# A change to a kernel

A Trainium2 kernel in raw Bass for eight cores. Each change is traced through the code before it is run; then its result is given, and at the end why.

## The inputs

From the reference program:

~~~python
kernel_name = 'mk_macaron_d1_jaxref_1024_bb3f45'
def setup_inputs(seed: int = 0):
    np.random.seed(seed)
    _w = jnp.asarray
    def _L0_attn_setup():
        import jax, jax.numpy as jnp
        import numpy as np
        B, S, E, H = (4, 4096, 1024, 16)
        D = E // H
        def _xavier(key, out_f, in_f):
            lim = float(np.sqrt(6.0 / (in_f + out_f)))
            return jax.random.uniform(key, (out_f, in_f), jnp.float32, -lim, lim)
        def _feature_map(t):
            return jax.nn.elu(t) + 1.0
        key = jax.random.key(seed)
        ks = jax.random.split(key, 9)
        x = jax.random.normal(ks[0], (B, S, E), jnp.float32)
        Wq = _xavier(ks[1], E, E)
        Wk = _xavier(ks[2], E, E)
        Wv = _xavier(ks[3], E, E)
        Wo = _xavier(ks[4], E, E)
        bq = jnp.zeros((E,), jnp.float32)
        bk = jnp.zeros((E,), jnp.float32)
        bv = jnp.zeros((E,), jnp.float32)
        bo = jnp.zeros((E,), jnp.float32)
        return {'x': x, 'Wq': Wq, 'bq': bq, 'Wk': Wk, 'bk': bk, 'Wv': Wv, 'bv': bv, 'Wo': Wo, 'bo': bo}
    _L0_attn_in = _L0_attn_setup()
    def _L0_ffn_setup():
        import jax, jax.numpy as jnp
        import numpy as np
        DIM = 1024
        MOE_HID = 512
        SHARED_HID = 2048
        N_EXPERTS = 16
        TOP_K = 2
        NORM_TOPK_PROB = True
        key = jax.random.key(seed)
        ks = jax.random.split(key, 9)
        s = 0.02
        x = jax.random.normal(ks[0], (2, 1024, DIM), dtype=jnp.float32)
        Wg = jax.random.normal(ks[1], (N_EXPERTS, DIM), dtype=jnp.float32) * s
        We_gate = jax.random.normal(ks[2], (N_EXPERTS, MOE_HID, DIM), dtype=jnp.float32) * s
        We_up = jax.random.normal(ks[3], (N_EXPERTS, MOE_HID, DIM), dtype=jnp.float32) * s
        We_down = jax.random.normal(ks[4], (N_EXPERTS, DIM, MOE_HID), dtype=jnp.float32) * s
        Ws_gate = jax.random.normal(ks[5], (SHARED_HID, DIM), dtype=jnp.float32) * s
        Ws_up = jax.random.normal(ks[6], (SHARED_HID, DIM), dtype=jnp.float32) * s
        Ws_down = jax.random.normal(ks[7], (DIM, SHARED_HID), dtype=jnp.float32) * s
        Wsg = jax.random.normal(ks[8], (1, DIM), dtype=jnp.float32) * s
        return {'x': x, 'Wg': Wg, 'We_gate': We_gate, 'We_up': We_up, 'We_down': We_down, 'Ws_gate': Ws_gate, 'Ws_up': Ws_up, 'Ws_down': Ws_down, 'Wsg': Wsg}
    _L0_ffn_in = _L0_ffn_setup()
    _d = {
        "L0_attn_x": _L0_attn_in["x"],
        "L0_attn_Wq": _L0_attn_in["Wq"],
        "L0_attn_bq": _L0_attn_in["bq"],
        "L0_attn_Wk": _L0_attn_in["Wk"],
        "L0_attn_bk": _L0_attn_in["bk"],
        "L0_attn_Wv": _L0_attn_in["Wv"],
        "L0_attn_bv": _L0_attn_in["bv"],
        "L0_attn_Wo": _L0_attn_in["Wo"],
        "L0_attn_bo": _L0_attn_in["bo"],
        "L0_ffn_Wg": _L0_ffn_in["Wg"],
        "L0_ffn_We_gate": _L0_ffn_in["We_gate"],
        "L0_ffn_We_up": _L0_ffn_in["We_up"],
        "L0_ffn_We_down": _L0_ffn_in["We_down"],
        "L0_ffn_Ws_gate": _L0_ffn_in["Ws_gate"],
        "L0_ffn_Ws_up": _L0_ffn_in["Ws_up"],
        "L0_ffn_Ws_down": _L0_ffn_in["Ws_down"],
        "L0_ffn_Wsg": _L0_ffn_in["Wsg"],
    }
    _x0 = _d["L0_attn_x"]
    _d["L0_attn_x"] = jax.random.normal(jax.random.fold_in(jax.random.key(seed), 1), (8, 2048, 1024), dtype=_x0.dtype)
    del _x0
    return _d
~~~

## The kernel

This version passes the check below. Parts that the changes do not touch are left out, as marked.

~~~python
import numpy as np
from contextlib import ExitStack
import concourse.bass as bass
import concourse.mybir as mybir
from concourse.bass_utils import run_bass_kernel_spmd
F32 = mybir.dt.float32
BF16 = mybir.dt.bfloat16
I32 = mybir.dt.int32
AF = mybir.ActivationFunctionType
ALU = mybir.AluOpType
AX = mybir.AxisListType
D = 1024
T = 2048
NTT = T // 128
NC = D // 128
NEXP = 16
HID = 512
SHID = 2048
NSTR = 3
NR = 47
PER = 16
SLOTS = NSTR * PER
LN_EPS = 1e-5
Z_EPS = 1e-6
FFN1, FFN2 = 0, 1
NYP = (4, 8)
LN_F1, LN_AT, LN_F2 = 0, 1, 2
LN_GROUPS = ([(0, 2), (2, 4), (4, 8), (8, 12), (12, 16)], [(t, t + 2) for t in range(0, 16, 2)],
             [(t, t + 4) for t in range(0, 16, 4)])
LN_G0 = (0, 5, 13)
SCRATCH = 4096
class Plan:
    def __init__(self, lead, tail):
# ... lines 34 to 41 left out
        self.S = {(u[1], u[2]): n for n, u in enumerate(self.units) if u[0] == "S"}
        self.R = {u[1]: n for n, u in enumerate(self.units) if u[0] == "R"}
        self.first = {self.S[7, b]: self.S[6, b] for b in range(4)} if len(tail) == 8 else {}
        self.G0, self.D0, self.A0, self.hslot, self.cons = [], [], [], [], []
        g = d = a = i = 0
        for n, u in enumerate(self.units):
# ... lines 48 to 56 left out
            elif n not in self.first.values():
                self.cons += [("add", a + o + 1) for o in range(8)]
                d += 8
                a += 8
        if len(tail) == 8:
            for n, u in enumerate(self.units):
                if u[0] == "S" and u[1] >= 6:
# ... lines 64 to 69 left out
P = [Plan("SSSS SSSS SS RRSRRSRRR SRSRRSRRSRRR SRSRRSRRSRRR SRRSRRRSRRRSRRRR SRRSRRRSRRRSRRRR",
# ... lines 71 to 73 left out
NU = len(P[0].units)
N_G = P[0].n_g
N_D = P[0].n_d
COMBINE = [
# ... lines 78 to 82 left out
SCALE = {(P[1].S[7, 1], 0): [0, 1], (P[1].S[7, 1], 1): [2, 3], (P[1].S[6, 2], 0): [4, 5], (P[1].S[6, 2], 1): [6, 7],
         (P[1].S[7, 2], 0): [8, 9], (P[1].S[7, 2], 1): [10], (P[1].S[6, 3], 0): [11], (P[1].S[6, 3], 1): [12, 13],
         (P[1].S[7, 3], 0): [14, 15]}
AUX = {
    FFN1: {(P[0].S[0, b], 0): [("lg", b)] for b in range(4)},
    FFN2: {(P[1].S[0, 0], 0): [("ln", 10)], (P[1].S[0, 0], 1): [("ln", 11)], (P[1].S[0, 0], 2): [("lg", 2)],
           **{(P[1].S[0, 1], j): [("ln", 12 + j)] for j in range(4)},
           (P[1].S[0, 2], 0): [("lg", 3)]},
}
for _b in range(3):
    for _j in range(4):
        AUX[FFN1].setdefault((P[0].S[0, _b], _j), []).append(("ln", 4 * _b + 4 + _j))
for _f in (FFN1, FFN2):
    AUX[_f][P[_f].S[1, 0], 3] = [("rank", 0)]
    AUX[_f][P[_f].S[1, 3], 1] = [("idx", 0)]
LG_UNIT = {FFN1: {P[0].S[0, b]: b for b in range(4)}, FFN2: {P[1].S[0, 0]: 2, P[1].S[0, 2]: 3}}
def build():
    nc = bass.Bass("TRN2", target_bir_lowering=False, dynamic_dma_scratch_size=SCRATCH)
    x_in = nc.dram_tensor("x_in", [T, D], F32, kind="ExternalInput")
    Wa = nc.dram_tensor("Wa", [4, 128, NC * D], F32, kind="ExternalInput")
    bq_c = nc.dram_tensor("bq_c", [128, NC], F32, kind="ExternalInput")
    b_r = nc.dram_tensor("b_r", [3, D], F32, kind="ExternalInput")
    wg_c = nc.dram_tensor("wg_c", [128, NC * 17], F32, kind="ExternalInput")
    We = [nc.dram_tensor(f"We{c}", [NEXP * 128, 4096], F32, kind="ExternalInput") for c in range(3)]
    Ws = nc.dram_tensor("Ws", [8 * 128, 6144], F32, kind="ExternalInput")
    out = nc.dram_tensor("out", [T, D], F32, kind="ExternalOutput")
    xnd = nc.dram_tensor("xnd", [T, D], BF16)
    ypair = nc.dram_tensor("ypair", [2 * T, D], F32)
    Wd = nc.dram_tensor("Wd", [NEXP * 128, 4096], BF16)
    with ExitStack() as ctx:
        top = [(nc.sbuf_base + 31) // 32 * 32]
        def sb(name, shape, dtype, at=None):
            n = int(np.prod(shape[1:])) * (2 if dtype == BF16 else 4)
            off = top[0] if at is None else at
            if at is None:
                top[0] = off + (n + 31) // 32 * 32
            return nc.alloc_sbuf_tensor_at(name, shape, dtype, offset=off)
        def sem(name):
            return ctx.enter_context(nc.semaphore(name))
        x_sb = sb("x_sb", [128, NTT, D], F32)
        xnT = sb("xnT", [128, NC, T], BF16)
        o_w3 = top[0]
        wst = [sb(f"wst{s}", [128, 3, 4096], BF16) for s in range(NSTR)]
        o_sl = top[0]
# ... lines 127 to 141 left out
        ones = sb("ones", [128, 128], BF16)
        wg = sb("wg", [128, NC, 17], BF16)
        tri = sb("tri", [128, 16, 16], BF16)
        c16 = sb("c16", [128, 16], F32)
        io48 = sb("io48", [128, 48], F32)
        io128 = sb("io128", [128, 128], BF16)
        tp1 = sb("tp1", [128, 16], F32)
        pcol = sb("pcol", [128, 1], F32)
        eps = sb("eps", [128, 1], F32)
        neg1 = sb("neg1", [128, 1], F32)
        bqs = sb("bqs", [128, NC], F32)
        wts = sb("wts", [128, 3, NTT], F32)
        thz = sb("thz", [128, NTT], F32)
        thd = sb("thd", [128, NTT], F32)
        dm = sb("dm", [128, NTT], F32)
        gat = sb("gat", [128, SLOTS], I32)
        sca = sb("sca", [128, SLOTS], I32)
        wli = sb("wli", [128, SLOTS], I32)
        bst = sb("bst", [128, 4, 12], F32)
        mv = sb("mv", [128, NTT, 2], F32)
        sd = sb("sd", [128, NTT], F32)
        rs = sb("rs", [128, NTT], F32)
        nb = sb("nb", [128, NTT], F32)
        den = sb("den", [128, 2, 16], F32)
        KVb = sb("KVb", [128, 8, 130], BF16)
        ksum = sb("ksum", [128, 8], F32)
        vadd = sb("vadd", [128, 8, 64], F32, o_sg)
        L17 = sb("L17", [128, NTT, 17], F32)
        o_w2 = o_w3 + 2 * 24576
        slab1 = sb("slab1", [128, 3, 2048], BF16, o_w2)
        hTx = sb("hTx", [128, 2, 2, 512], BF16, o_xg + 8192)
        xn = [sb(f"xn{j}", [128, D], BF16, o_y + 2048 * j) for j in range(8)]
        yp = [sb(f"yp{j}", [128, 2, D], F32, at) for j, at in enumerate(
            (o_xg, o_w2 + 16384, o_w3, o_w3 + 8192, o_w3 + 16384, o_w3 + 24576,
             o_w3 + 32768, o_w3 + 40960))]
        wo = sb("wo", [128, NC, D], BF16, o_w3)
        wq = sb("wq", [128, NC, D], BF16, o_w3 + 16384)
        wv = sb("wv", [128, NC, D], BF16, o_w3 + 32768)
        wk = sb("wk", [128, NC, D], BF16, o_w3 + 49152)
        bk2 = sb("bk2", [2, D], BF16, o_y + 8192)
        bvr = sb("bvr", [128, 16, 64], BF16, o_y + 10240)
        Vp = [sb(f"Vp{j}", [128, 16, 65], BF16, o_sl + 4096 + 2080 * j) for j in range(2)]
        Ks = sb("Ks", [128, 2, D], BF16, o_hts)
        ek = sb("ek", [128, 2, 512], BF16, o_sg)
        eq = sb("eq", [128, 2, 512], BF16, o_hts)
        rq = sb("rq", [128, 2, 512], BF16, o_hts + 2048)
        Ob = sb("Ob", [128, 16, 64], BF16, o_sg)
        QT = [sb("QT0", [128, NC, 512], BF16, o_xg), sb("QT1", [128, NC, 512], BF16, o_w2 + 16384)]
        OT = sb("OT", [128, 2, NC, 128], BF16, o_w2 + 12288)
        bor = sb("bor", [128, D], BF16, o_h)
        Aoh = sb("Aoh", [128, 32, 128], BF16, o_y)
        Bf = sb("Bf", [128, 32, 3, 48], BF16, o_y + 8192)
        gt1 = sb("gt1", [128, 16, 16], F32, o_y + 17408)
        gt2 = sb("gt2", [128, 16, 16], F32, o_y + 18432)
        cmp = sb("cmp", [128, 48, 16], BF16, o_y + 17408)
        oh1 = sb("oh1", [128, 16, 16], F32, o_y + 19456)
        oh2 = sb("oh2", [128, 16, 16], F32, o_y + 20480)
        M = sb("M", [128, 16, 16], BF16, o_y + 21504)
        ixs = sb("ixs", [128, 3, 48], F32, o_y + 22016)
        gv = sb("gv", [128, 4, 16], F32, o_y + 22592)
        gs = sb("gs", [128, 3, 32], F32, o_y + 22848)
        gj = sb("gj", [128, 3, 48], F32, o_y + 23232)
        pb = [ctx.enter_context(nc.psum_tensor(f"pb{i}", [128, 512], F32)) for i in range(8)]
        pT6 = pb[6][:, :].bitcast(BF16)
        pT7 = pb[7][:, :].bitcast(BF16)
        s_x = [sem(f"x_loaded{t}") for t in range(NTT)]
        s_c = sem("bq_loaded")
        s_wg = sem("wg_loaded")
        s_x1 = [sem(f"xn1_stored{j}") for j in range(8)]
        s_x2 = [sem(f"xn2_stored{j}") for j in range(6)]
        s_w = [[sem(f"w{s}{c}_loaded") for c in range(3)] for s in range(NSTR)]
        s_sl = [sem(f"slab_loaded{c}") for c in range(3)]
        s_sl1 = [sem(f"slab1_loaded{c}") for c in range(3)]
        s_ga = [sem(f"rows_gathered{j}") for j in range(4)]
        s_sc = [sem(f"y_scattered{j}") for j in range(3)]
        s_yp = [sem(f"ypair_loaded{j}") for j in range(8)]
        s_wa = [sem(f"attn_w_loaded{j}") for j in range(4)]
        s_bk = [sem("k_bias_loaded"), sem("v_bias_loaded")]
        s_bo = sem("o_bias_loaded")
        s_wd = [sem(f"down_w_copied{j}") for j in range(2)]
        s_out = [sem(f"out_stored{j}") for j in range(2)]
        p_set = sem("pool_consts")
        p_at = sem("attn_rows_set")
        p_xg = sem("rows_zeroed")
        p_bo = sem("o_bias_added")
        p_mx = sem("pair_summed")
        a_mx = sem("pair_scaled")
        e_ln = sem("xn_transposed")
        e_lg = sem("logits_done")
        e_rk = sem("ranks_done")
        e_ix = sem("slots_inverted")
        e_x = sem("rows_transposed")
        e_g = sem("gate_mm")
        e_u = sem("up_mm")
        e_h = sem("h_transposed")
        e_d = sem("down_mm")
        e_k = sem("k_mm")
        e_v = sem("v_mm")
        e_kv = sem("kv_mm")
        e_q = sem("q_mm")
        e_nm = sem("num_mm")
        e_ot = sem("o_transposed")
# ... lines 244 to 264 left out
        d_h = sem("h_done")
        d_ht = sem("hT_copied")
        d_ad = sem("x_plus_shared")
        d_c0 = sem("x_plus_first")
        d_cb = sem("x_plus_second")
        d_k = sem("k_features")
        d_kb = sem("kv_block_steps")
        d_ks = sem("k_sums")
        d_va = sem("v_bias_terms")
        d_q = sem("q_features")
        d_den = sem("den_steps")
        d_o = sem("o_scaled")
        d_at = sem("x_plus_attn")
        block = ctx.enter_context(nc.Block())
        NGATE = 50
        G_M, G_TH, G_WL, G_W, G_AB, G_IX = 12, 13, 25, 36, 43, 50
        CONSTS = 14
        def xcol(kc, t0, n):
            return xnT[:, kc, t0:t0 + n]
        def lg_ap(bank, b):
            return pb[bank][:, b * 68:(b + 1) * 68]
        def lg_bank(f, b):
            return (6, 0, 7, 7)[b] if f == FFN2 else 7
        def of_stream(j):
            return len(range(j, NR, NSTR))
        def sw(f, k):
            return 16 * (f * of_stream(k % NSTR) + k // NSTR + 1)
        def sl_count(f, g):
            return 16 * (f * 7 + (1 if g == 0 else g))
        def yp_count(f, t):
            return t // 4 + 1 if f == FFN1 else (4 if t % 8 < 4 else 0) + t // 8 + 1
        def slot(l, t):
            return t % (8, 4, 6)[l]
        def xnd_stored(e, f):
            for j, sm in enumerate((s_x1, s_x2)[f]):
                e.wait_ge(sm, 16 * len(range(j, NTT, (8, 6)[f])))
        def ln_bank(i):
            return pb[2 + i][:, :].bitcast(BF16) if i < 4 else pT6
        def ln_group(l, t):
            return [b for b, g in enumerate(LN_GROUPS[l]) if g[0] <= t < g[1]][0]
        def slab_of(f, g):
            return slab1 if g == 1 or (f == FFN2 and g == 7) else slab
        def hid(f, n, hc):
            j = P[f].hslot[n]
            return hTs[:, j, hc, :] if j < 2 else hTx[:, j - 2, hc, :]
        @block.tensor
        def _(e):
            def ln_tile(l, t):
                i = l * NTT + t
                e.wait_ge(a_xn, i + 1)
                if i > 4:
                    e.wait_ge(a_ln, i)
                pt = ln_bank(i)
                for kc in range(NC):
                    m = e.transpose(pt[:, kc * 128:(kc + 1) * 128], xn[slot(l, t)][:, kc * 128:(kc + 1) * 128],
                                    ident[:, :])
                m.then_inc(e_ln, 1)
            def logits(f, b):
                l = LN_F1 if f == FFN1 else LN_F2
                e.wait_ge(a_ln, l * NTT + 4 * b + 4)
                e.wait_ge(d_lc, f * 4 + b)
                bank = lg_bank(f, b)
                for t in range(4 * b, 4 * b + 4):
                    for kc in range(NC):
                        m = e.matmul(pb[bank][:, t * 17:(t + 1) * 17], xcol(kc, t * 128, 128), wg[:, kc, :],
                                     start=(kc == 0), stop=(kc == NC - 1))
                m.then_inc(e_lg, 1)
            def rank(f):
                e.wait_ge(d_g, f * NGATE + G_M)
                e.wait_ge(d_lc, f * 4 + 4)
                e.matmul(pb[7][:, 0:256], upper[:, :], M[:, :, :].rearrange("p t e -> p (t e)"),
                         start=True, stop=False, skip_group_check=True)
                for t in range(NTT):
                    m = e.matmul(pb[7][:, (t + 1) * 16:272], ones[:, :],
                                 bass.AP(M, t * 16, [[256, 128], [0, NTT - t], [1, 16]]),
                                 start=False, stop=(t == NTT - 1), skip_group_check=True)
                m.then_inc(e_rk, 1)
            def invert(f):
                e.wait_ge(d_g, f * NGATE + G_AB)
                for kt in range(32):
                    n = 96 if kt < 16 else 144
                    m = e.matmul(pb[7][:, 0:n], Aoh[:, kt, :],
                                 Bf[:, kt, :, :].rearrange("p a j -> p (a j)")[:, 0:n],
                                 start=(kt == 0), stop=(kt == 31), skip_group_check=True)
                m.then_inc(e_ix, 1)
            def aux(f, n, j):
                for kind, a in AUX[f].get((n, j), []):
                    if kind == "ln":
                        ln_tile(LN_F1 if f == FFN1 else LN_F2, a)
                    elif kind == "lg":
                        logits(f, a)
                    elif kind == "rank":
                        rank(f)
                    else:
                        invert(f)
            def rows_T(f, n):
                for k in P[f].rows.get(n, []):
                    if k == 0:
                        e.wait_ge(a_ln, (NTT if f == FFN1 else 3 * NTT))
                    e.wait_ge(a_xt, f * NR + k)
                    e.wait_ge(s_ga[k % 3], 16 * (f * of_stream(k % 3) + k // 3 + 1))
                    for kc in range(NC):
                        m = e.transpose(pT6[:, kc * 128:(kc + 1) * 128], xg[k % 3][:, kc * 128:(kc + 1) * 128],
                                        ident[:, :])
                    m.then_inc(e_x, 1)
            def h_T(f, n):
                if n and P[f].units[n - 1][0] == "R":
                    k = P[f].units[n - 1][1]
                    e.wait_ge(d_h, f * N_G + P[f].G0[n - 1] + 1)
                    e.wait_ge(d_ht, f * NR + k)
                    if k == 0:
                        e.wait_ge(d_g, f * NGATE + 44)
                    for kc in range(4):
                        m = e.transpose(pT7[:, kc * 128:(kc + 1) * 128], h_r[:, kc * 128:(kc + 1) * 128],
                                        ident[:, :])
                    m.then_inc(e_h, 1)
            def down_s(f, n, o0, o1):
                if n < 0 or P[f].units[n][0] != "S" or n in P[f].first.values():
                    return
                parts = [P[f].first[n], n] if n in P[f].first else [n]
                e.wait_ge(d_h, f * N_G + P[f].G0[n] + 2)
# ... lines 386 to 399 left out
            def down_r(f, n):
                if n < 0 or P[f].units[n][0] != "R":
                    return
                a = P[f].units[n][1]
                e.wait_ge(d_ht, f * NR + a + 1)
# ... lines 405 to 413 left out
            def slab_in(f, g, c):
                if g == 1:
                    e.wait_ge(s_sl1[c], 16 * (f + 1))
                elif f == FFN2 and g == 7:
                    e.wait_ge(s_sl1[c], 48)
                else:
                    e.wait_ge(s_sl[c], sl_count(f, g))
            def drained(f, q):
                if q >= 4:
                    who, cnt = P[f].cons[q - 4]
                    if who == "add":
                        e.wait_ge(d_ad, f * 256 + cnt)
                    else:
                        e.wait_ge(a_y, f * 2 * NR + cnt)
            def ffn(f):
                l = LN_F1 if f == FFN1 else LN_F2
                for n, (kind, a, b) in enumerate(P[f].units):
                    i = f * N_G + P[f].G0[n]
# ... lines 432 to 482 left out
            for t in range(4):
                ln_tile(LN_F1, t)
            ffn(FFN1)
            ln_tile(LN_AT, 0)
# ... lines 487 to 489 left out
            def kv(t):
                e.wait_ge(d_k, 2 * t + 2)
                e.wait_ge(a_v, 2 * t + 2)
                for pr in range(8):
                    bank = (4, 5, 7)[pr // 3]
                    c0 = (pr % 3) * 130
                    m = e.matmul(pb[bank][:, c0:c0 + 130], Ks[:, t % 2, pr * 128:(pr + 1) * 128],
                                 Vp[t % 2][:, 2 * pr:2 * pr + 2, :].rearrange("p a b -> p (a b)"),
                                 start=(t == 0 and pr % 3 == 0), stop=(t == NTT - 1), skip_group_check=True)
                m.then_inc(e_kv, 1)
# ... lines 500 to 529 left out
            def q_mm(i):
                blk, qc = divmod(i, NC)
                if i == 0:
                    e.wait_ge(s_wa[2], 16)
                    e.wait_ge(d_k, 2 * NTT)
                    e.wait_ge(a_ek, 2 * NTT)
                if i >= 2:
                    e.wait_ge(a_rq, i - 1)
                for kc in range(NC):
                    m = e.matmul(pb[i % 2][:, :], wq[:, kc, qc * 128:(qc + 1) * 128], xcol(kc, blk * 512, 512),
                                 start=(kc == 0), stop=(kc == NC - 1))
                m.then_inc(e_q, 1)
            def num(t):
                blk = t // 4
                e.wait_ge(d_kb, 13)
                e.wait_ge(d_q, 8 * blk + 8)
                if t:
                    e.wait_ge(d_o, 3 * t)
                for pr in range(8):
                    bank = 2 + pr // 3
                    c0 = (pr % 3) * 130
                    m = e.matmul(pb[bank][:, c0:c0 + 130], QT[blk % 2][:, pr, (t % 4) * 128:(t % 4) * 128 + 128],
                                 KVb[:, pr, :], start=True, stop=True)
                m.then_inc(e_nm, 1)
            def out_T(t):
                e.wait_ge(d_o, 3 * t + 3)
                if t:
                    e.wait_ge(a_ot, t)
                of = Ob[:, :, :].rearrange("p h c -> p (h c)")
                for kc in range(NC):
                    m = e.transpose(pT6[:, kc * 128:(kc + 1) * 128], of[:, kc * 128:(kc + 1) * 128], ident[:, :])
                m.then_inc(e_ot, 1)
            def proj(t):
                e.wait_ge(a_ot, t + 1)
                if t == 0:
                    e.wait_ge(s_wa[3], 16)
                for n in range(2):
                    if t:
                        e.wait_ge(d_at, 2 * t - 1 + n)
                    bank = (5, 7)[n]
                    for kc in range(NC):
                        m = e.matmul(pb[bank][:, :], OT[:, t % 2, kc, :], wo[:, kc, n * 512:(n + 1) * 512],
                                     start=(kc == 0), stop=(kc == NC - 1))
                    m.then_inc(e_wo, 1)
            for i in range(NC):
                q_mm(i)
            for t in range(NTT):
                num(t)
                if t in (10, 14):
                    e.wait_ge(a_ot, t)
                    logits(FFN2, (t - 10) // 4)
                if t < 12:
                    q_mm(8 + 2 * t)
                    q_mm(9 + 2 * t)
                if t >= 6:
                    e.wait_ge(a_ot, t)
                    if t == 10:
                        e.wait_ge(d_lc, 5)
                    ln_tile(LN_F2, t - 6)
                if t:
                    proj(t - 1)
                if t >= 6:
                    e.wait_ge(a_ln, 2 * NTT + t - 5)
                out_T(t)
            proj(NTT - 1)
            e.wait_ge(d_at, 2 * NTT)
            e.wait_ge(d_o, 3 * NTT)
            e.wait_ge(a_rq, 32)
            e.wait_ge(d_lc, 6)
            ffn(FFN2)
            down_s(FFN2, NU - 1, 0, 8)
        @block.scalar
        def _(e):
            def std(l, b):
                s = slice(*LN_GROUPS[l][b])
                e.wait_ge(d_mv, l * NTT + s.stop)
                e.activation(sd[:, s], mv[:, s, 1], AF.Sqrt,
                             bias=eps[:, :]).then_inc(a_sq, 1)
            def norm(l, t):
                i = l * NTT + t
                e.wait_ge(d_rs, LN_G0[l] + ln_group(l, t) + 1)
                if l == LN_F1 and t >= 8:
                    e.wait_ge(e_ln, i - 7)
                    e.wait_ge(s_x1[t % 8], 16)
                if l == LN_AT:
                    e.wait_ge(e_ln, i - 3)
                if l == LN_F2:
                    e.wait_ge(e_ln, i - 5 if t >= 6 else 2 * NTT)
                    if t >= 6:
                        e.wait_ge(s_x2[t % 6], 16 * (t // 6))
                e.activation(xn[slot(l, t)][:, :], x_sb[:, t, :], AF.Identity, bias=nb[:, t:t + 1],
                             scale=rs[:, t:t + 1]).then_inc(a_xn, 1)
            def ln_copy(l, t):
                i = l * NTT + t
                e.wait_ge(e_ln, i + 1)
                e.activation(xnT[:, :, t * 128:(t + 1) * 128], ln_bank(i).rearrange("p (c t) -> p c t", t=128),
                             AF.Copy).then_inc(a_ln, 1)
            def tanh_z(f, b):
                e.wait_ge(d_lc, f * 4 + b + 1)
                e.activation(thz[:, 4 * b:4 * b + 4], L17[:, 4 * b:4 * b + 4, 16], AF.Tanh,
                             scale=0.5).then_inc(a_tz, 1)
            def tanh_d(f):
                e.wait_ge(d_g, f * NGATE + G_TH)
                e.activation(thd[:, :], dm[:, :], AF.Tanh, scale=0.5).then_inc(a_td, 1)
            def aux(f, n, j):
                for kind, a in AUX[f].get((n, j), []):
                    if kind == "ln":
                        ln_copy(LN_F1 if f == FFN1 else LN_F2, a)
            def silu(i):
                e.wait_ge(e_g, i + 1)
                if i >= 2:
                    e.wait_ge(d_h, i - 1)
                e.activation(sg[:, i % 2, :], pb[0][:, :], AF.Silu).then_inc(a_sg, 1)
            def y_copy(f, n):
                if n >= 0 and P[f].units[n][0] == "R":
                    k = P[f].units[n][1]
                    if k >= 3:
                        e.wait_ge(s_sc[k % 3], 16 * (f * of_stream(k % 3) + k // 3))
                    for o in range(2):
                        q = P[f].D0[n] + o
                        e.wait_ge(e_d, f * N_D + q + 1)
                        e.activation(y[k % 3][:, o * 512:(o + 1) * 512], pb[2 + q % 4][:, :],
                                     AF.Copy).then_inc(a_y, 1)
            def scale_pairs(f, n, hc):
                for t in SCALE.get((n, hc), []) if f == FFN2 else []:
                    e.wait_ge(s_yp[t % NYP[f]], 32 * yp_count(f, t))
                    e.wait_ge(d_g, f * NGATE + G_W)
                    for k in range(2):
                        e.activation(yp[t % NYP[f]][:, k, :], yp[t % NYP[f]][:, k, :], AF.Copy,
                                     scale=wts[:, k, t:t + 1]).then_inc(a_mx, 1)
            def ffn(f):
                for n, (kind, a, b) in enumerate(P[f].units):
# ... lines 662 to 665 left out
                    if first and b < 3:
                        norm(LN_F1, 4 * b + 6)
                    if kind == "S":
                        aux(f, n, 1)
                        if first and b < 3:
                            norm(LN_F1, 4 * b + 7)
                        y_copy(f, n - 1)
                        scale_pairs(f, n, 0)
# ... lines 674 to 681 left out
                    if first and b < 2:
                        std(LN_F1, b + 3)
                        norm(LN_F1, 4 * b + 8)
                        norm(LN_F1, 4 * b + 9)
                    if f == FFN2 and kind == "S" and a == 0 and b == 0:
                        for t in range(12, 16):
                            norm(LN_F2, t)
                    for k in P[f].rows.get(n, []):
                        e.wait_ge(e_x, f * NR + k + 1)
# ... lines 691 to 699 left out
            for b in range(2):
                std(LN_F1, b)
                for t in (2 * b, 2 * b + 1):
                    norm(LN_F1, t)
                for t in (2 * b, 2 * b + 1):
                    ln_copy(LN_F1, t)
            std(LN_F1, 2)
            norm(LN_F1, 4)
            norm(LN_F1, 5)
            ffn(FFN1)
            ln_copy(LN_AT, 0)
            e.wait_ge(p_at, 3)
            for t in range(NTT):
                for n in range(2):
# ... lines 714 to 717 left out
                    else:
                        e.wait_ge(d_h, N_G)
                    e.activation(ek[:, n, :], pb[n][:, :], AF.Exp, bias=neg1[:, :]).then_inc(a_ek, 1)
                for n in range(2):
                    e.wait_ge(e_v, 2 * t + n + 1)
# ... lines 723 to 732 left out
            def q_act(i):
                if i >= 2:
                    e.wait_ge(d_q, i - 1)
                else:
                    e.wait_ge(e_kv, NTT)
                qc = i % NC
                e.wait_ge(e_q, i + 1)
                e.wait_ge(s_c, 16)
                e.activation(eq[:, i % 2, :], pb[i % 2][:, :], AF.Exp, bias=bqs[:, qc:qc + 1]).then_inc(a_eq, 1)
                e.activation(rq[:, i % 2, :], pb[i % 2][:, :], AF.Relu, bias=bqs[:, qc:qc + 1]).then_inc(a_rq, 1)
            for i in range(NC):
                q_act(i)
            for t in range(NTT):
# ... lines 746 to 748 left out
                if t >= 5:
                    norm(LN_F2, t - 5)
                if t >= 6:
                    ln_copy(LN_F2, t - 6)
                e.wait_ge(e_ot, t + 1)
                if t >= 2:
                    e.wait_ge(e_wo, 2 * (t - 1))
                e.activation(OT[:, t % 2, :, :].rearrange("p c t -> p (c t)"), pT6, AF.Copy).then_inc(a_ot, 1)
                if t in (10, 14):
                    tanh_z(FFN2, (t - 10) // 4)
                if t % 4 == 0 and t:
                    std(LN_F2, t // 4 - 1)
            norm(LN_F2, 11)
            std(LN_F2, 3)
            ffn(FFN2)
            y_copy(FFN2, NU - 1)
        @block.vector
        def _(e):
            def stats(l, t):
                i = l * NTT + t
                if l == LN_F1:
                    e.wait_ge(s_x[t], 16)
                if l == LN_AT:
                    e.wait_ge(d_cb, t + 1)
                if l == LN_F2:
                    e.wait_ge(d_at, 2 * t + 2)
                if i >= 4:
                    e.wait_ge(d_mv, i - 3)
                for c in range(2):
                    e.bn_stats(bst[:, t % 4, 6 * c:6 * c + 6], x_sb[:, t, c * 512:(c + 1) * 512]).then_inc(d_st, 1)
                e.wait_ge(d_st, 2 * i + 2)
                if l and t == 0:
                    e.wait_ge(a_sq, LN_G0[l])
                e.bn_aggr(mv[:, t, :], bst[:, t % 4, :]).then_inc(d_mv, 1)
            def scales(l, b):
                i = LN_G0[l] + b
                s = slice(*LN_GROUPS[l][b])
                e.wait_ge(a_sq, i + 1)
                if l:
                    e.wait_ge(a_xn, l * NTT)
                e.reciprocal(rs[:, s], sd[:, s]).then_inc(d_rc, 1)
                e.wait_ge(d_rc, i + 1)
                e.scalar_tensor_tensor(nb[:, s], mv[:, s, 0], -1.0, rs[:, s], op0=ALU.mult, op1=ALU.mult
                                       ).then_inc(d_rs, 1)
            def logits_copy(f, b):
                e.wait_ge(e_lg, f * 4 + b + 1)
                if f:
                    e.wait_ge(d_g, NGATE)
                    e.wait_ge(a_tz, 4)
                e.tensor_copy(L17[:, 4 * b:4 * b + 4, :].rearrange("p t e -> p (t e)"),
                              lg_ap(lg_bank(f, b), b)).then_inc(d_lc, 1)
            def sig(f, b):
                e.wait_ge(a_tz, f * 4 + b + 1)
                if f:
                    e.wait_ge(d_ad, 256)
                e.tensor_scalar(wts[:, 2, 4 * b:4 * b + 4], thz[:, 4 * b:4 * b + 4], 0.25, 0.25,
                                op0=ALU.mult, op1=ALU.add).then_inc(d_sig, 1)
# ... lines 806 to 808 left out
            def over_e(j):
                return bass.AP(gv, j * 16, [[64, 128], [1, 16], [0, 16]])
            def top_first(f):
                g = f * NGATE
# ... lines 813 to 844 left out
            sl, tl, rr = gs[:, 0, :], gs[:, 1, :], gs[:, 2, :]
            ej, wf, sm = gj[:, 0, :], gj[:, 1, :], gj[:, 2, :]
            e3, w3, m3 = [gj[:, j, :].rearrange("p (s i) -> p s i", i=16) for j in range(3)]
            BIG = 12582912.0
# ... lines 849 to 908 left out
            def tile_hot(f):
                g = f * NGATE
                e.wait_ge(d_g, g + 33)
                xnd_stored(e, f)
                e.tensor_tensor(Bf[:, :, 2, :], bass.AP(io48, 0, [[48, 128], [0, 32], [1, 48]]),
                                bass.AP(gs, 32, [[96, 128], [1, 32], [0, 48]]), op=ALU.is_equal).then_inc(d_g, 1)
            def tile_fields(f):
                g = f * NGATE
                e.wait_ge(d_g, g + 37)
                for k in range(2):
                    op = e.tensor_tensor(Bf[:, 16 * k:16 * k + 16, 0, :], Bf[:, 16 * k:16 * k + 16, 2, :],
                                         bass.AP(tp1, 0, [[16, 128], [1, 16], [0, 48]]), op=ALU.mult)
                op.then_inc(d_g, 1)
                e.tensor_scalar(Bf[:, :, 1, :], Bf[:, :, 2, :], pcol[:, :], None, op0=ALU.mult).then_inc(d_g, 1)
            def row_hot(f, q):
                g = f * NGATE
                e.wait_ge(d_g, g + 34)
                xnd_stored(e, f)
                e.tensor_tensor(Aoh[:, 8 * q:8 * q + 8, :], bass.AP(io128, 0, [[128, 128], [0, 8], [1, 128]]),
                                bass.AP(gs, 64 + 8 * q, [[96, 128], [1, 8], [0, 128]]), op=ALU.is_equal
                                ).then_inc(d_g, 1)
# ... lines 930 to 975 left out
            def tail_point(f, n, p):
                for t in COMBINE[f].get((n, p), []):
                    combine(f, t)
                    if f == FFN1:
                        stats(LN_AT, t)
                    if f == FFN1 and t == 1:
                        scales(LN_AT, 0)
            def add_shared(f, n, o0, o1):
                if n < 0 or P[f].units[n][0] != "S" or n in P[f].first.values():
                    return
                kind, a, b = P[f].units[n]
                if o0 == 0:
# ... lines 988 to 998 left out
                for o in range(o0, o1):
                    t = 4 * b + o // 2
                    q = P[f].D0[n] + o
                    xs = x_sb[:, t, (o % 2) * 512:(o % 2) * 512 + 512]
                    e.wait_ge(e_d, f * N_D + q + 1)
                    e.scalar_tensor_tensor(xs, pb[2 + q % 4][:, :], wts[:, 2, t:t + 1], xs,
                                           op0=ALU.mult, op1=ALU.add).then_inc(d_ad, 1)
                added[f][b] = f * 256 + P[f].A0[n] + o1
            def combine(f, t):
                i = f * NTT + t
                if f == FFN2:
                    e.wait_ge(p_mx, t + 1)
                    e.wait_ge(d_ad, added[f][t // 4])
                    e.tensor_tensor(x_sb[:, t, :], x_sb[:, t, :], yp[t % NYP[f]][:, 0, :], op=ALU.add).then_inc(d_cb, 1)
                    mixed[f] = i + 1
                    return
                e.wait_ge(s_yp[t % NYP[f]], 32 * yp_count(f, t))
                e.wait_ge(d_ad, added[f][t // 4])
                e.wait_ge(d_g, f * NGATE + G_W)
                e.scalar_tensor_tensor(x_sb[:, t, :], yp[t % NYP[f]][:, 0, :], wts[:, 0, t:t + 1], x_sb[:, t, :],
                                       op0=ALU.mult, op1=ALU.add).then_inc(d_c0, 1)
                e.wait_ge(d_c0, i + 1)
                e.scalar_tensor_tensor(x_sb[:, t, :], yp[t % NYP[f]][:, 1, :], wts[:, 1, t:t + 1], x_sb[:, t, :],
                                       op0=ALU.mult, op1=ALU.add).then_inc(d_cb, 1)
                mixed[f] = i + 1
            def hT_copy(f, n):
                if n >= 0 and P[f].units[n][0] == "R":
                    k = P[f].units[n][1]
                    e.wait_ge(e_h, f * NR + k + 1)
                    e.tensor_copy(hT_r[:, :, :].rearrange("p c t -> p (c t)"), pT7[:, 0:512]).then_inc(d_ht, 1)
            def hidden(f, n, hc):
                i = f * N_G + P[f].G0[n]
                e.wait_ge(a_sg, i + hc + 1)
                e.wait_ge(e_u, i + hc + 1)
                dst = hid(f, n, hc) if P[f].units[n][0] == "S" else h_r[:, :]
                e.tensor_tensor(dst, sg[:, (i + hc) % 2, :], pb[1][:, :], op=ALU.mult).then_inc(d_h, 1)
            def ffn(f):
                for n, (kind, a, b) in enumerate(P[f].units):
# ... lines 1037 to 1043 left out
                    add_shared(f, n - 1, 0, 2)
                    if n in LG_UNIT[f] and not (f == FFN2 and LG_UNIT[f][n] == 2):
                        logits_copy(f, LG_UNIT[f][n])
                    hidden(f, n, 0)
                    if f == FFN1 and a == 0 and b < 2:
                        stats(LN_F1, 4 * b + 8)
                        stats(LN_F1, 4 * b + 9)
                    gate_point(f, n, 1)
                    add_shared(f, n - 1, 2, 4)
                    gate_point(f, n, 2)
                    tail_point(f, n, 2)
                    add_shared(f, n - 1, 4, 6)
                    if n in LG_UNIT[f] and f == FFN2 and LG_UNIT[f][n] == 2:
                        logits_copy(f, LG_UNIT[f][n])
                    hidden(f, n, 1)
# ... lines 1059 to 1062 left out
                    if f == FFN1 and a == 0 and b < 2:
                        stats(LN_F1, 4 * b + 10)
                        stats(LN_F1, 4 * b + 11)
                        scales(LN_F1, b + 3)
                    gate_point(f, n, 4)
                    tail_point(f, n, 4)
                add_shared(f, NU - 1, 0, 8)
            for b in range(3):
                for t in range(*LN_GROUPS[LN_F1][b]):
                    stats(LN_F1, t)
                scales(LN_F1, b)
            ffn(FFN1)
            for t in range(NTT):
# ... lines 1076 to 1092 left out
            def q_feat(i):
                blk, qc = divmod(i, NC)
                e.wait_ge(a_rq, i + 1)
                if blk >= 2:
                    e.wait_ge(e_nm, 4 * (blk - 1))
                if blk < 2 and qc == 0:
                    e.wait_ge(d_cb, NTT)
                e.scalar_tensor_tensor(QT[blk % 2][:, qc, :], eq[:, i % 2, :], 1.0, rq[:, i % 2, :],
                                       op0=ALU.min, op1=ALU.add).then_inc(d_q, 1)
# ... lines 1102 to 1125 left out
            for t in range(NTT):
# ... lines 1127 to 1142 left out
                if t in (10, 14):
                    logits_copy(FFN2, (t - 10) // 4)
                if t < 12:
                    q_feat(8 + 2 * t)
                    q_feat(9 + 2 * t)
                if t:
                    for n in range(2):
                        xs = x_sb[:, t - 1, n * 512:(n + 1) * 512]
                        e.wait_ge(p_bo, t)
                        e.wait_ge(e_wo, 2 * (t - 1) + n + 1)
                        e.tensor_tensor(xs, xs, pb[(5, 7)[n]][:, :], op=ALU.add).then_inc(d_at, 1)
                    stats(LN_F2, t - 1)
                if t % 4 == 0 and t:
                    scales(LN_F2, t // 4 - 1)
                if t in (10, 14):
                    sig(FFN2, (t - 10) // 4)
            for n in range(2):
                xs = x_sb[:, NTT - 1, n * 512:(n + 1) * 512]
                e.wait_ge(p_bo, NTT)
                e.wait_ge(e_wo, 2 * (NTT - 1) + n + 1)
                e.tensor_tensor(xs, xs, pb[(5, 7)[n]][:, :], op=ALU.add).then_inc(d_at, 1)
            stats(LN_F2, NTT - 1)
            scales(LN_F2, 3)
            ffn(FFN2)
        @block.gpsimd
        def _(e):
# ... lines 1169 to 1171 left out
            def shared(dst, sems, g, c):
                e.dma_start(dst[:, c, :], Ws[g * 128:(g + 1) * 128, c * 2048:(c + 1) * 2048]).then_inc(sems[c], 16)
# ... lines 1174 to 1208 left out
            def weights(f, k, c):
                s, i = k % NSTR, k // NSTR
                j = s * PER + i
                if f == FFN2 and k == 1 and c == 2:
                    for h in range(2):
                        e.wait_ge(s_wd[h], 8 * NEXP)
                e.indirect_dma_start(
                    out=wst[s][:, c, :], out_offset=None, in_=(Wd if f == FFN2 and c == 2 else We[c])[:, :],
                    in_offset=bass.IndirectOffsetOnAxis(ap=wli[:, j:j + 1], axis=0),
                    bounds_check=r_w, oob_is_err=False).then_inc(s_w[s][c], 16)
            def gather(f, k):
                j = (k % NSTR) * PER + k // NSTR
                if k >= 3:
                    e.wait_ge(e_x, f * NR + k - 2)
                e.indirect_dma_start(
                    out=xg[k % 3][:, :], out_offset=None, in_=xnd[:, :],
                    in_offset=bass.IndirectOffsetOnAxis(ap=gat[:, j:j + 1], axis=0),
                    bounds_check=r_x, oob_is_err=False).then_inc(s_ga[k % 3], 16)
            def scatter(f, k):
                j = (k % NSTR) * PER + k // NSTR
                e.wait_ge(a_y, f * 2 * NR + 2 * k + 2)
                e.indirect_dma_start(
                    out=ypair[:, :], out_offset=bass.IndirectOffsetOnAxis(ap=sca[:, j:j + 1], axis=0),
                    in_=y[k % 3][:, :], in_offset=None,
                    bounds_check=r_y, oob_is_err=False).then_inc(s_sc[k % 3], 16)
            def next_shared(f, n, c):
                if n < 0 or P[f].units[n][0] != "S" or P[f].units[n][2] != 3 or P[f].units[n][1] in ((1, 7), (1, 6, 7))[f]:
                    return
                g = P[f].units[n][1]
                if c == 2:
                    e.wait_ge(e_d, f * N_D + P[f].D0[n] + 8)
                else:
                    e.wait_ge((e_g, e_u)[c], f * N_G + P[f].G0[n] + 2)
                shared(slab, s_sl, 2 if g == 0 else g + 1, c)
            def ffn(f):
                for n, (kind, a, b) in enumerate(P[f].units):
                    i = f * N_G + P[f].G0[n]
                    if n > 1 and P[f].units[n - 2][0] == "R":
                        scatter(f, P[f].units[n - 2][1])
                    next_shared(f, n, 0)
                    next_shared(f, n, 1)
                    next_shared(f, n - 1, 2)
                    if kind == "S" and a == 1 and b == 1:
                        e.wait_ge(d_g, f * NGATE + G_WL)
                        for c in range(3):
                            weights(f, 1, c)
                    if kind == "S" and a == 1 and b == 3:
                        e.wait_ge(d_g, f * NGATE + G_IX)
                        for j in range(3):
                            e.memset(xg[j][:, :], 0.0).then_inc(p_xg, 1)
                        e.wait_ge(p_xg, 3 * (f + 1))
                        for k in range(3):
                            gather(f, k)
                    if kind == "S" and a == 2 and b == 0:
                        e.wait_ge(e_d, f * N_D + P[f].D0[P[f].S[1, 3]] + 8)
                        for c in range(3):
                            weights(f, 2, c)
                    if kind == "R":
                        if a == 0:
                            gather(f, 3)
                        if a + 4 < NR:
                            gather(f, a + 4)
                        if a + NSTR < NR:
                            e.wait_ge(e_g, i + 1)
                            weights(f, a + NSTR, 0)
                            e.wait_ge(e_u, i + 1)
                            weights(f, a + NSTR, 1)
                    if n and P[f].units[n - 1][0] == "R":
                        k = P[f].units[n - 1][1]
                        e.wait_ge(e_d, f * N_D + P[f].D0[n - 1] + 2)
                        if k + NSTR < NR:
                            weights(f, k + NSTR, 2)
                        if f == FFN2 and k == NR - 1:
                            for c in range(3):
                                shared(slab1, s_sl1, 7, c)
            def attn_w(dst, j):
                e.dma_start(dst[:, :, :].rearrange("p c o -> p (c o)"), Wa[j, :, :]).then_inc(s_wa[j], 16)
            def bias_rows():
                e.wait_ge(s_sc[2], 16 * of_stream(2))
                e.memset(bk2[:, :], 1.0).then_inc(p_at, 1)
                e.wait_ge(p_at, 1)
                e.dma_start(bk2[0:1, :], b_r[0:1, :]).then_inc(s_bk[0], 16)
                e.dma_start(bvr[:, :, :].rearrange("p h c -> p (h c)"), bass.AP(b_r, D, [[0, 128], [1, D]])).then_inc(s_bk[1], 16)
            def v_ones():
                e.wait_ge(e_d, N_D)
                for j in range(2):
                    e.memset(Vp[j][:, :, 64:65], 1.0).then_inc(p_at, 1)
                e.dma_start(bor[:, :], bass.AP(b_r, 2 * D, [[0, 128], [1, D]])).then_inc(s_bo, 16)
            def add_o_bias(t):
                e.wait_ge(a_xn, NTT + t + 1)
                e.tensor_tensor(x_sb[:, t, :], x_sb[:, t, :], bor[:, :], op=ALU.add).then_inc(p_bo, 1)
            def copy_down(i):
                if i >= 2:
                    e.wait_ge(s_wd[i % 2], 16 * (i // 2))
                e.dma_start(Wd[i * 128:(i + 1) * 128, :], We[2][i * 128:(i + 1) * 128, :]).then_inc(s_wd[i % 2], 16)
# ... lines 1304 to 1309 left out
            attn_w(wq, 2)
            e.wait_ge(s_bo, 16)
            for t in range(12):
                add_o_bias(t)
            e.wait_ge(d_cb, NTT)
            attn_w(wo, 3)
            for t in range(12, NTT):
                add_o_bias(t)
            for i in range(3):
                copy_down(i)
            e.wait_ge(e_kv, NTT)
            for c in range(3):
                shared(slab, s_sl, 0, c)
            for c in range(3):
                shared(slab1, s_sl1, 1, c)
            for i in range(3, NEXP):
                copy_down(i)
            e.wait_ge(e_wo, 2 * NTT)
            for c in range(3):
                e.dma_start(wst[0][:, c, :], We[c][0:128, :]).then_inc(s_w[0][c], 16)
            ffn(FFN2)
            for t in range(NTT):
                pair = yp[t % NYP[FFN2]]
                e.wait_ge(a_mx, 2 * t + 2)
                e.tensor_tensor(pair[:, 0, :], pair[:, 0, :], pair[:, 1, :], op=ALU.add).then_inc(p_mx, 1)
            for j in range(3):
                e.wait_ge(s_sc[j], 32 * of_stream(j))
        @block.sync
        def _(e):
            e.dma_start(bqs[:, :], bq_c[:, :]).then_inc(s_c, 16)
            def store_xn(l, t):
                e.wait_ge(a_xn, l * NTT + t + 1)
                e.dma_start(xnd[t * 128:(t + 1) * 128, :], xn[slot(l, t)][:, :]).then_inc((s_x1 if l == LN_F1 else s_x2)[slot(l, t)], 16)
            def load_pair(f, t):
                if t == 0:
                    for j in range(3):
                        e.wait_ge(s_sc[j], 16 * of_stream(j) * (f + 1))
                if f == FFN1 and t == 4:
                    e.wait_ge(s_wa[1], 16)
                if t >= NYP[f]:
                    e.wait_ge(d_cb, f * NTT + t - NYP[f] + 1)
                for k in range(2):
                    e.dma_start(yp[t % NYP[f]][:, k, :], ypair[k * T + t * 128:k * T + (t + 1) * 128, :]
                                ).then_inc(s_yp[t % NYP[f]], 16)
            for t in range(NTT):
                e.dma_start(x_sb[:, t, :], x_in[t * 128:(t + 1) * 128, :]).then_inc(s_x[t], 16)
            for t in range(NTT):
                store_xn(LN_F1, t)
            for t in range(NTT):
                load_pair(FFN1, t)
            for t in range(NTT):
                store_xn(LN_F2, t)
            def store_out(b):
                for t in range(4 * b, 4 * b + 4):
                    e.wait_ge(d_cb, NTT + t + 1)
                    e.wait_ge(d_ad, 256 + P[FFN2].A0[P[FFN2].S[7, b]] + 2 * (t % 4) + 2)
                    e.dma_start(out[t * 128:(t + 1) * 128, :], x_sb[:, t, :]).then_inc(s_out[t % 2], 16)
            for t in range(12):
                load_pair(FFN2, t)
            store_out(0)
            for t in range(12, 16):
                load_pair(FFN2, t)
            for b in range(1, 4):
                store_out(b)
            for j in range(2):
                e.wait_ge(s_out[j], 16 * 8)
    return nc
def _stage(inputs):
    f = np.float32
    def arr(k):
        return np.asarray(inputs[k], dtype=f)
    def rows(w):
        o, d = w.shape
        return w.T.reshape(d // 128, 128, o).transpose(1, 0, 2).reshape(128, -1)
    c = np.ascontiguousarray
    Wa = c(np.stack([rows(arr(f"L0_attn_W{n}")) for n in ("k", "v", "q", "o")], 0))
# ... lines 1386 to 1398 left out
    for core in range(8):
        m = dict(shared)
        m["x_in"] = c(x[core])
        in_maps.append(m)
    return in_maps
def kernel(**inputs):
    in_maps = _stage(inputs)
    nc = build()
    res = run_bass_kernel_spmd(nc, in_maps, core_ids=list(range(8)))
    out = np.stack([np.asarray(r["out"]) for r in res.results], axis=0)
    return np.ascontiguousarray(out.astype(np.float32))
~~~

## The check

Each version is built for the chip and then run in the instruction-level simulator with its race detector on. The run must end, and the outputs must be finite and agree with the reference within bounds. A version can fail by a data race, a semaphore race, a deadlock, NaN or inf, wrong values, a read of memory that it has not written, or a refusal by the build. The simulator fills memory that was never written with NaN and refuses most reads of bytes that still belong to an earlier tile.

## Change 1, to the kernel above

~~~diff
--- before.py
+++ after.py
@@ -171,6 +171,7 @@
         slab1 = sb("slab1", [128, 3, 2048], BF16, o_w2)
         hTx = sb("hTx", [128, 2, 2, 512], BF16, o_xg + 8192)
         xn = [sb(f"xn{j}", [128, D], BF16, o_y + 2048 * j) for j in range(8)]
+        xn2 = xn[:6] + [sb(f"xn2{j}", [128, D], BF16, o_w3 + 32768 + 2048 * j) for j in range(8)]
         yp = [sb(f"yp{j}", [128, 2, D], F32, at) for j, at in enumerate(
             (o_xg, o_w2 + 16384, o_w3, o_w3 + 8192, o_w3 + 16384, o_w3 + 24576,
              o_w3 + 32768, o_w3 + 40960))]
@@ -208,7 +209,7 @@
         s_c = sem("bq_loaded")
         s_wg = sem("wg_loaded")
         s_x1 = [sem(f"xn1_stored{j}") for j in range(8)]
-        s_x2 = [sem(f"xn2_stored{j}") for j in range(6)]
+        s_x2 = [sem(f"xn2_stored{j}") for j in range(14)]
         s_w = [[sem(f"w{s}{c}_loaded") for c in range(3)] for s in range(NSTR)]
         s_sl = [sem(f"slab_loaded{c}") for c in range(3)]
         s_sl1 = [sem(f"slab1_loaded{c}") for c in range(3)]
@@ -294,10 +295,12 @@
         def yp_count(f, t):
             return t // 4 + 1 if f == FFN1 else (4 if t % 8 < 4 else 0) + t // 8 + 1
         def slot(l, t):
-            return t % (8, 4, 6)[l]
+            return t % (8, 4, 14)[l]
+        def row_buf(l, t):
+            return (xn2 if l == LN_F2 else xn)[slot(l, t)]
         def xnd_stored(e, f):
             for j, sm in enumerate((s_x1, s_x2)[f]):
-                e.wait_ge(sm, 16 * len(range(j, NTT, (8, 6)[f])))
+                e.wait_ge(sm, 16 * len(range(j, NTT, (8, 14)[f])))
         def ln_bank(i):
             return pb[2 + i][:, :].bitcast(BF16) if i < 4 else pT6
         def ln_group(l, t):
@@ -316,7 +319,7 @@
                     e.wait_ge(a_ln, i)
                 pt = ln_bank(i)
                 for kc in range(NC):
-                    m = e.transpose(pt[:, kc * 128:(kc + 1) * 128], xn[slot(l, t)][:, kc * 128:(kc + 1) * 128],
+                    m = e.transpose(pt[:, kc * 128:(kc + 1) * 128], row_buf(l, t)[:, kc * 128:(kc + 1) * 128],
                                     ident[:, :])
                 m.then_inc(e_ln, 1)
             def logits(f, b):
@@ -614,10 +617,11 @@
                 if l == LN_AT:
                     e.wait_ge(e_ln, i - 3)
                 if l == LN_F2:
-                    e.wait_ge(e_ln, i - 5 if t >= 6 else 2 * NTT)
-                    if t >= 6:
-                        e.wait_ge(s_x2[t % 6], 16 * (t // 6))
-                e.activation(xn[slot(l, t)][:, :], x_sb[:, t, :], AF.Identity, bias=nb[:, t:t + 1],
+                    e.wait_ge(e_ln, 2 * NTT)
+                    if t >= 14:
+                        e.wait_ge(e_ln, i - 13)
+                        e.wait_ge(s_x2[t - 14], 16)
+                e.activation(row_buf(l, t)[:, :], x_sb[:, t, :], AF.Identity, bias=nb[:, t:t + 1],
                              scale=rs[:, t:t + 1]).then_inc(a_xn, 1)
             def ln_copy(l, t):
                 i = l * NTT + t
@@ -1250,6 +1254,9 @@
                     next_shared(f, n - 1, 2)
                     if kind == "S" and a == 1 and b == 1:
                         e.wait_ge(d_g, f * NGATE + G_WL)
+                        if f == FFN2:
+                            for j in range(6, 14):
+                                e.wait_ge(s_x2[j], 16)
                         for c in range(3):
                             weights(f, 1, c)
                     if kind == "S" and a == 1 and b == 3:
@@ -1339,7 +1346,7 @@
             e.dma_start(bqs[:, :], bq_c[:, :]).then_inc(s_c, 16)
             def store_xn(l, t):
                 e.wait_ge(a_xn, l * NTT + t + 1)
-                e.dma_start(xnd[t * 128:(t + 1) * 128, :], xn[slot(l, t)][:, :]).then_inc((s_x1 if l == LN_F1 else s_x2)[slot(l, t)], 16)
+                e.dma_start(xnd[t * 128:(t + 1) * 128, :], row_buf(l, t)[:, :]).then_inc((s_x1 if l == LN_F1 else s_x2)[slot(l, t)], 16)
             def load_pair(f, t):
                 if t == 0:
                     for j in range(3):
~~~

### Trace

1. The diff, hunk by hunk.
 - `xn2` is added: `xn[:6]` plus eight tiles of 2048 bytes at `o_w3 + 32768 + 2048 * j`.
 - `s_x2` grows from 6 to 14 semaphores.
 - `slot` for LN_F2 becomes `t % 14`, `row_buf` picks the tile, and `xnd_stored` counts with 14.
 - `ln_tile` reads `row_buf(l, t)`.
 - `norm` for LN_F2 always waits `e_ln >= 32`. For t >= 14 it also waits `e_ln >= i - 13` and `s_x2[t - 14] >= 16`.
 - The gpsimd queue waits `s_x2[6..13] >= 16` before `weights(FFN2, 1, c)`.
 - `store_xn` reads `row_buf`.

2. Which bytes are these? One row tile is 1024 bf16 values, so 2048 bytes. Index 6 starts at o_w3+32768, and index 13 covers o_w3+47104 to o_w3+49152. Each `wst` tile is 3*4096*2 = 24576 bytes, so `wst[1]` is o_w3+24576 to o_w3+49152. The new tiles are therefore exactly `wst[1]` for c = 1 and c = 2. They also equal `wv` (o_w3+32768, 16384 bytes) and FFN2's `yp[6]` and `yp[7]`. They stop at `o_w2`, so `slab1`, `OT` and `QT[1]` are untouched. `wq` ends at o_w3+32768 and `wo` at o_w3+16384. No new space is taken. The names `xn20` to `xn27` do not collide with `xn0` to `xn7`.

3. Is `wv` still being read when tile 6 is written? The scalar loop runs `norm(LN_F2, t - 5)`, so tile 6 is written at t = 11. Earlier on the same engine, `q_act(0)` and `q_act(1)` did `e.wait_ge(e_kv, NTT)`. `kv(15)` waits `a_v >= 32`, and the printed scalar lines wait `e_v` up to 32 before those copies. All V products are therefore finished. The wait on `s_wa[1]` inside the V code is left out, but sync's `load_pair(FFN1, 4)` also waits for it, so the loading itself is an unchanged part. FFN1's pairs use only `yp[0..3]`, at o_xg, o_w2+16384, o_w3 and o_w3+8192: disjoint.

4. What do the dropped waits in `norm` leave open? Tiles 0..5 keep `e_ln >= 32`, which covers LN_AT's transposes from slots 0..3. Before, tile 6 reused slot 0 and needed `e_ln >= 33` and `s_x2[0] >= 16`. Now tiles 6..13 have fresh slots and nothing to wait for there. Tile 14 goes to slot 0: i = 46, i - 13 = 33, so tile 0 (i = 32) has been transposed, and `s_x2[0] >= 16` says its store landed. Tile 15 goes to slot 1 with 34 and `s_x2[1] >= 16`. Both reuses are covered.

5. Does the `s_x2` arithmetic agree? Over 16 tiles, slots 0 and 1 are stored twice (32) and slots 2..13 once (16). `len(range(j, 16, 14))` gives 2, 2, then 1. Could the wait of `s_x2[0] >= 16` be met by mixed increments? The second store into slot 0 waits `a_xn >= 47`, which follows norm 14, which follows that wait. The Trainium skill's DMA page warns that in-flight transfers sharing a semaphore can fill each other's count; here only one transfer per semaphore is in flight.

6. `weights(FFN2, 1, 1)` and `weights(FFN2, 1, 2)` overwrite the new tiles. Are the stores out of them done? The added loop waits each of slots 6..13 for 16, their only and final value, and the full 16 means the transfer has finished. The loop stands before all three loads, and slots 0..5 are not in that memory.

7. Are TensorE's transposes from them done? Tiles 10 and 11 are transposed in `P[1].S[0, 0]`, and tiles 12..15 in `S[0, 1]`. Before the gpsimd queue gets to the unit with a = 1, b = 1, it passes `next_shared(FFN2, S[0,3], 0)`. Its group 0 is not in `(1, 6, 7)`, so it waits `e_g` for both gate products of S[0,3]. Matmuls complete in program order, and those products follow S[0,1]. So tile 13's read is finished. The gate chain gives a second order: `logits(FFN2, 3)` waits `a_ln >= 48`, though `weight_rows` and `gate_point` are partly left out. The unit string of `P[1]` is also unprinted; the S[0,*] before S[1,1] order follows from the gate's own dependencies.

8. Is there an earlier writer of `wst[1]` in FFN2? The gpsimd preload is `wst[0][:, c, :]`, at o_w3 to o_w3+24576. `copy_down` moves DRAM to DRAM, and `shared` fills `slab` and `slab1`. The next write is k = 1, already covered. `yp[6]` and `yp[7]` are loaded only after every FFN2 scatter, much later.

9. Could the new gpsimd wait close a cycle? Stores are issued by sync in order, after all `load_pair(FFN1, t)`, which end before attention needs them. Store 13 needs `a_xn >= 46`. Norms 12..15 run on the scalar engine within S[0,0]. Norm 14 needs store 0 and tile 0's transpose, both long past. None of these needs `weights(FFN2, 1, c)`; expert rows use those only after S[1,3]. No cycle appears.

10. Does running norms earlier upset `ln_tile` or the PSUM bank? `ln_tile` waits `a_xn >= i + 1`, and `a_xn` still rises in tile order. The bank `pT6` is guarded by `a_ln >= i`, unchanged. `norm` still waits `d_rs` for its group, and group 3's `std` precedes `ffn(FFN2)`.

11. Reuse of the `xn` slots by `Aoh` and `Bf`: `row_hot` and `tile_hot` call `xnd_stored`, which now waits all 14 semaphores at final counts. That also orders the `gather` reads of `xnd` through `G_IX`. Transposes from slots 0 and 1 (tiles 14, 15) precede the logits that feed `M`. `xn[5]` shares bytes with `bvr`, and that reuse of slot 5 by tile 5 is unchanged; `xn[4]` shares bytes with `bk2`, whose readers in the K and V phase precede the `e_kv` wait; tile 4 is normalized at t = 9, after it.

12. Eight more semaphores: the printed lists give about 75 for DMA, with some tens of engine ones besides, partly unprinted. The total looks under the 256 on the core that the Trainium skill's overview states, of which some are reserved.

13. Weighing: no fault was found. The riskiest access is the indirect load into `wst[1]` over rows still being stored or transposed. It is closed by `for j in range(6, 14): e.wait_ge(s_x2[j], 16)` together with `next_shared`'s wait on `e_g`. The version is expected to pass.

Verdict before the run: it passes the check (chance of passing: 90 in 100).

### Result

The version passed the check.

## Why change 1 passed

A near version failed with a data race:

~~~text
RaceCondition: Single-core race (core 0)
WRITE(wst1_46) without proper synchronization with prior op READ(xn20_100) that updates xn2_stored6 to 16, but this WRITE only waited on xn2_stored6 >= 0. Both are SDMA packets (numbered per (queue, engine) ring, over the whole run, in the order their producers registered them): prior is packets on HWDGE queue of SP (qSPDynamicHW) engines 0,1,2,3,4,5,6,7,8,9,10,11,12,13,14,15 (#71 on engine 0); current is packets on SWDGE queue 0 (qPoolDynamic) engines 0,1,2,3,4,5,6,7,8,9,10,11,12,13,14,15 (#296 on engine 0): different DMA queues, and nothing but a waited semaphore orders packets across queues [cut]
[cut]
~~~

From that version to this one:

~~~diff
--- before.py
+++ after.py
@@ -1255,4 +1255,7 @@
                     if kind == "S" and a == 1 and b == 1:
                         e.wait_ge(d_g, f * NGATE + G_WL)
+                        if f == FFN2:
+                            for j in range(6, 14):
+                                e.wait_ge(s_x2[j], 16)
                         for c in range(3):
                             weights(f, 1, c)
~~~

The riskiest place is `weights(f, 1, c)` in FFN2. `xn2[6]` to `xn2[13]` occupy o_w3+32768 to o_w3+49152, exactly the c = 1 and c = 2 parts of `wst[1]`. The SP queue's stores read those tiles, while the Pool queue's indirect loads overwrite them.

The near version differs only by lacking the `e.wait_ge(s_x2[j], 16)` loop. Its message names that pair: WRITE `wst1_46` against READ `xn20_100`, the store that brings `xn2_stored6` to 16, with the write having waited only for `>= 0`. The other seven tiles were likely exposed in the same way; the message names one.

The earlier wait there, `d_g` at `G_WL` = 25, does not help: the printed callers of `xnd_stored`, `tile_hot` and `row_hot`, first wait for `g + 33` and `g + 34`.

The deciding rule comes from the message and from the Trainium skill's DMA page: DMAs are not ordered across queues, and only a waited completion semaphore orders them. Slots 6 to 13 are stored once each, so 16 is the full count. The transposes are covered separately: `next_shared` at S[0,3] waits on `e_g`, behind S[0,1] on TensorE. A simulator pass is not a chip run.

The trace in hindsight. Step 6 decided it, with step 2's byte map. Step 12's "about 75 for DMA" is a loose count: the printed lists, from `s_x` to `s_out`, give 73 before the diff and 81 with its eight more, and the build accepted the total. Step 11's "whose readers in the K and V phase precede the `e_kv` wait" rests on left-out lines, since no reader of `bk2` is printed; that reuse of slots 4 and 5 is unchanged by the diff. Step 7's unit order and step 9's expert rows rest on the unprinted `P[1]` string. The pass settles, in the simulator, the doubts about a cycle and the reuse of `wv` bytes, and, in the build, the semaphore space.

To carry over. When row buffers are moved into memory that another queue's DMA later refills, check that the refill waits for the full completion count of every store reading those bytes, and separately for the compute readers.
